# A change to a kernel

A Trainium2 kernel in raw Bass. Each change is traced through the code before it is run; then its result is given, and at the end why.

## The inputs

From the reference program:

~~~python
kernel_name = 'mk_xattn_seq_d1_seqx_r2_8eb94e'
_drawn_inputs = setup_inputs
def setup_inputs(seed: int=0):
    np.random.seed(seed)
    _w = jnp.asarray
    def _rec_inputs():
        import jax
        import jax.numpy as jnp
        _rk = jax.random.key(seed)
        x = -0.000125 + 0.9999 * jax.random.normal(jax.random.fold_in(_rk, 1), (16, 256, 1024), jnp.float32)
        _lenS = 256 - jax.random.randint(jax.random.fold_in(_rk, 7), (16,), 0, max(1, 256 // 4) + 1, jnp.int32)
        _lenS2 = 256 - jax.random.randint(jax.random.fold_in(_rk, 8), (16,), 0, max(1, 256 // 4) + 1, jnp.int32)
        _ctx_1024P = jax.random.normal(jax.random.fold_in(_rk, 11), (16, 16, 512), jnp.float32)
        _ctx_1024c = jax.random.dirichlet(jax.random.fold_in(_rk, 511), 0.3 * jnp.ones((16,), jnp.float32), (16, 256))
        _ctx_1024t = jnp.einsum('bsk,bkd->bsd', _ctx_1024c, _ctx_1024P)
        _ctx_1024t = _ctx_1024t * jax.lax.rsqrt(jnp.mean(jnp.square(_ctx_1024t)) + 1e-12) * 0.953939
        ctx_1024 = 4.13588e-05 + 0.999923 * (_ctx_1024t + 0.3 * jax.random.normal(jax.random.fold_in(_rk, 611), (16, 256, 512), jnp.float32))
        return (x, ctx_1024)
    x, ctx_1024 = _rec_inputs()
    def _L0_xattn_setup():
        import jax, jax.numpy as jnp
        import numpy as np
        EPS = 1e-06
        def _rmsnorm(x, w):
            var = jnp.mean(jnp.square(x), axis=-1, keepdims=True)
            return x * jax.lax.rsqrt(var + EPS) * w
        key = jax.random.key(seed)
        ks = jax.random.split(key, 6)
        B, N, M = (4, 2048, 1024)
        d_model, memory_dim = (1024, 512)
        hidden_states = jax.random.normal(ks[0], (B, N, d_model), dtype=jnp.float32)
        memory = jax.random.normal(ks[1], (B, M, memory_dim), dtype=jnp.float32)
        W_mem = jax.random.normal(ks[2], (d_model, memory_dim), dtype=jnp.float32) / np.sqrt(memory_dim)
        W_gate = jax.random.normal(ks[3], (d_model, 2 * d_model), dtype=jnp.float32) / np.sqrt(2 * d_model)
        b_gate = jax.random.normal(ks[4], (d_model,), dtype=jnp.float32) * 0.01
        norm_w = jnp.ones((d_model,), dtype=jnp.float32)
        return {'hidden_states': hidden_states, 'memory': memory, 'W_mem': W_mem, 'W_gate': W_gate, 'b_gate': b_gate, 'norm_w': norm_w}
    _L0_xattn_all = _L0_xattn_setup()
    _L0_xattn_in = {k: v for k, v in _L0_xattn_all.items() if k in ('W_mem', 'W_gate', 'b_gate', 'norm_w')}
    del _L0_xattn_all
    return {'x': x, 'ctx_1024': ctx_1024, 'L0_xattn_W_mem': _L0_xattn_in['W_mem'], 'L0_xattn_W_gate': _L0_xattn_in['W_gate'], 'L0_xattn_b_gate': _L0_xattn_in['b_gate'], 'L0_xattn_norm_w': _L0_xattn_in['norm_w']}
def setup_inputs(seed=0):
    import zlib
    import numpy as np
    out = dict(_drawn_inputs(seed))
    spreads = {'L0_xattn_norm_w': (1.0, 0.2)}
    factors = {'L0_xattn_b_gate': 50.264}
    for name, (base, spread) in spreads.items():
        noise = np.random.default_rng([zlib.crc32(name.encode()), seed]).standard_normal(out[name].shape)
        drawn = base * np.exp(spread * noise) if base else spread * noise
        out[name] = jnp.asarray(drawn.astype(out[name].dtype))
    for name, factor in factors.items():
        out[name] = (out[name] * factor).astype(out[name].dtype)
    return out
~~~

## The kernel

This version passes the check below. Parts that the changes do not touch are left out, as marked.

~~~python
from contextlib import ExitStack
from itertools import accumulate
import concourse.bass as bass
from concourse import mybir
F32 = mybir.dt.float32
F32R = mybir.dt.float32r
ACT = mybir.ActivationFunctionType
ALU = mybir.AluOpType
AX = mybir.AxisListType
PART = 128
BANK = 512
EPS = 1e-6
KB = 1024
N_PROD = 7
S2, S1, S3, S4 = 2, 3, 4, 5
T2, T1, T3, B22, T4 = 2, 3, 4, 5, 6
def build(nc, xr, xt, x, ct, c, wq_src, wt, g1, g2t, b_gate, norm_w, out):
    B = x.shape[0]
    N, D = 256, 1024
# ... lines 20 to 23 left out
    NR = 4
    SCALE = 1.0 / float(D) ** 0.5
    DMA = 16
    P7 = N_PROD
    with ExitStack() as ctx:
        def sem(name):
            return ctx.enter_context(nc.semaphore(name))
# ... lines 31 to 33 left out
        wbld = nc.dram_tensor("wb_low_spill", [2, N_PROD, PART, 2, BANK], F32).ap()
        arena = ctx.enter_context(nc.sbuf_tensor("arena", [PART, 207 * KB // 4], F32))
        base = nc.lookup_mloc(arena).addr
        def at(name, shape, dtype, kb):
            return nc.alloc_sbuf_tensor_at(name, shape, dtype, offset=base + int(kb * KB))
        def raw_low(name, shape, kb):
            return at(f"{name}_raw", shape, F32, kb), at(f"{name}_l", shape, F32R, kb)
# ... lines 41 to 45 left out
        g1_raw, g1_l = zip(*[raw_low(f"g1_{i}", [PART, 4, BANK], G1_AT[i] + 8) for i in range(P7)])
        b11_came = at("b11_came", [PART, 4, BANK], F32, G1_AT[6])
        t2_made = at("t2_made", [PART, 4, BANK], F32, G1_AT[4])
# ... lines 49 to 52 left out
        A21_AT = 121
        bias = at("bias", [PART, D], F32, 145)
# ... lines 55 to 59 left out
        xh = [at(f"xh{i}", [PART, 4, PART], F32R, 177 + 2 * i) for i in range(XH)]
        z = [at(f"z{p}", [PART, NB, D], F32, 185 + 8 * p) for p in range(2)]
        def quadrants(name, kb):
            return raw_low(name, [PART, 4, NR, PART], kb)
        r_a11, _ = quadrants("r_a11", 165)
# ... lines 65 to 67 left out
        r_a21, r_a21l = quadrants("r_a21", 121)
        r_a22, r_a22l = quadrants("r_a22", 113)
        r_s1, r_s2l = quadrants("r_s1", 137)
# ... lines 71 to 81 stand in the diff
        b22_raw, b22_l = zip(*[raw_low(f"b22_{s}", [PART, 2, 4, N], (1, 193)[s % 2]) for s in range(SB)])
        t1_raw, t1_l = raw_low("yt1", [PART, 2, 4, N], 17)
        t2_raw, t2_l = raw_low("yt2", [PART, 2, 4, N], 25)
        t4_raw, t4_l = raw_low("yt4", [PART, 2, 4, N], 65)
        WS_AT = {S2: 33, S1: 41, S3: 49, S4: 57}
        ws_h = {j: at(f"ws{j}_h", [PART, 4, N], F32R, WS_AT[j]) for j in WS_AT}
        ws = {j: raw_low(f"ws{j}", [PART, 4, N], WS_AT[j] + 4) for j in WS_AT}
        wq = [at(f"wq{i}", [PART, 4, N], F32, (201, 157, 185, 189)[i]) for i in range(4)]
        YH = 3
        yh = [at(f"yh{i}", [PART, 2, 4, N], F32R, 73 + 8 * i) for i in range(YH)]
        Y_SLOTS = 3
        y = [at(f"y{i}", [PART, 2, 2, N], F32, (105, 201, 145)[i]) for i in range(Y_SLOTS)]
        LOW_AT = [161 + 4 * i for i in range(8)] + [29, 145, 193, 197, 201, 77]
        HIGH_AT = [157, 109, 113, 117, 129, 133] + [33 + 4 * i for i in range(6)] + [137, 141]
        wb_h = [[at(f"wb{m}_{i}h", [PART, 2, BANK], F32R, HIGH_AT[2 * i + m]) for i in range(P7)] for m in range(2)]
        wb_l = [[at(f"wb{m}_{i}l", [PART, 2, BANK], F32R, LOW_AT[2 * i + m]) for i in range(P7)] for m in range(2)]
# ... lines 98 to 121 left out
        psum = ctx.enter_context(nc.psum_tensor("psum", [PART, 8, BANK], F32))
        def bank(i):
            return psum[:, i, :]
        HALF = [slice(BANK * h, BANK * h + BANK) for h in range(2)]
        r_first_in = [sem(f"r_first{c}_in") for c in range(2)]
# ... lines 127 to 136 stand in the diff
        zr_last = [sem(f"zr_last{j}_stored") for j in range(NR)]
        w_in = {q: sem(f"w{q[0]}{q[1]}_in") for q in W_ORDER}
        w_high, w_low = sem("w_high"), sem("w_low")
        x_in = [sem(f"x{p}_in") for p in range(2)]
        x_sum, x_high, x_low = sem("x_sum"), sem("x_high"), sem("x_low")
        gx_mm, gx_z = sem("gx_mm"), sem("gx_z")
        z_stored = [sem(f"z{p}_stored") for p in range(2)]
        b11_in, b21_in = sem("b11_in"), sem("b21_in")
        b12_in, b22_in = [sem(f"b12_{p}_in") for p in range(2)], [sem(f"b22_{p}_in") for p in range(2)]
        wq_in = [sem(f"wq{i}_in") for i in range(4)]
        ws_sum, ws_high, ws_low = sem("ws_sum"), sem("ws_high"), sem("ws_low")
# ... lines 148 to 154 stand in the diff
        wbh_in = [sem(f"wbh{i}_in") for i in range(P7)]
        wbl_in = [sem(f"wbl{i}_in") for i in range(P7)]
        yt_in, ct_in, c_in, norm_in = sem("yt_in"), sem("ct_in"), sem("c_in"), sem("norm_in")
        zb_in = [sem(f"zb{p}_in") for p in range(2)]
        xrow_in = [sem(f"xrow{nb}_in") for nb in range(NB)]
# ... lines 160 to 171 left out
        sq_done, guarded_done, rstd_done, row_done = (sem("sq_done"), sem("guarded_done"), sem("rstd_done"),
                                                      sem("row_done"))
# ... lines 174 to 182 stand in the diff
        def x_count(n):
            return n - X_FIRST + 5 * NR + 1
        def x_block(p, i):
            quad = {0: (slice(0, 4), slice(0, PART)), 1: (slice(4, 8), slice(0, PART)),
                    S3: (slice(0, 4), slice(PART, N)), 6: (slice(4, 8), slice(PART, N))}
# ... lines 188 to 190 left out
            j = {S1: 0, S2: 1, S4: 2}[i]
            return xsum_raw[p][j][:, :, :], xsum_l[p][j][:, :, :]
        def y_block(s, i):
            return {0: (b11_raw, b11_l), 1: (b21_raw, b21_l), T3: (b12_raw[s], b12_l[s]), B22: (b22_raw[s], b22_l[s]),
                    T1: (t1_raw, t1_l), T2: (t2_raw, t2_l), T4: (t4_raw, t4_l)}[i]
# ... lines 196 to 200 left out
        WP = [1, T2, T4, B22, T3, T1]
        WP_FROM = {1: [(1, 0)], B22: [(1, 1)], T1: [(0, 1), (0, 0)], T3: [(1, 1), (0, 1)],
                   T2: [(1, 1), (0, 1), (0, 0)], T4: [(1, 0)]}
# ... lines 204 to 210 stand in the diff
        def wp_direct(n):
# ... lines 212 to 220 stand in the diff
            return (NR if i in (0, 2, 4, 6) else 0) + j
        Y_ORDER = [0, 1, 2, 3, 4, 6, 5]
# ... lines 223 to 237 left out
        WS_CUT = {S1: 1, S2: 2, S3: 3, S4: 4}
        def ws_raw(j):
            return wq[1][:, :, :] if j == S1 else ws[j][0][:, :, :]
        block = ctx.enter_context(nc.Block())
        @block.sync
        def _(sp):
            def load_first(k):
                if k == 0:
                    for c in range(2):
                        sp.dma_start(r_a11[:, 0, 2 * c:2 * c + 2, :], xr[0][:, 0, 2 * c:2 * c + 2, :]
# ... lines 248 to 254 stand in the diff
                ks = slice(2 * h, 2 * h + 2)
                sp.dma_start(r_a12[:, ks, :, :], xr[1][:, ks, :, :]).then_inc(r12_in[h], DMA)
                sp.dma_start(g1_raw[T4][:, ks, :], g1[2][:, ks, :]).then_inc(g1_b21_in[h], DMA)
# ... lines 258 to 265 stand in the diff
                    sp.wait_ge(gx_z, NR * stage + j + 1)
                    sp.dma_start(zd[j][:, nb, HALF[h]], zr[place][j][:, :]).then_inc(signals[j], DMA)
            store_zr(1, 0, 0, 0, [zr_first] * NR)
            sp.wait_ge(gx_mm, 3 * NR)
# ... lines 270 to 276 stand in the diff
            def load_wq(q):
                kh, eh = ((0, 1), (1, 1), (0, 0), (1, 0))[q]
                sp.dma_start(wq[q][:, :, :], wq_src[kh, eh]).then_inc(wq_in[q], DMA)
            def load_x_block(s, kh, pair):
                dst, signal = {(0, 0): (b11_raw, b11_in), (1, 0): (b21_raw, b21_in),
                               (0, 1): (b12_raw[s], b12_in[s % 2]), (1, 1): (b22_raw[s], b22_in[s % 2])}[kh, pair]
                for j in range(2):
                    n = 2 * pair + j
                    src = g2t[n] if s == 0 else xt[4 * (s - 1) + n]
                    sp.dma_start(dst[:, j, :, :], src[:, 4 * kh:4 * kh + 4, :]).then_inc(signal, DMA)
            def k_quarter_stored(e, d):
                m = ((0, 0), (0, 1), (1, 1), (1, 0)).index((e, d))
# ... lines 289 to 310 stand in the diff
                if b + 2 < B:
                    sp.dma_start(xs_raw[b % 2][:, :, :], xt[b + 2]).then_inc(x_in[b % 2], DMA)
                n = b - WT_FROM
                if 0 <= n < N_WT:
                    store_wp(n)
# ... lines 316 to 319 left out
                if 0 <= n + 1 < N_WT:
                    load_wp(n + 1)
                elif n == N_WT:
                    sp.wait_ge(wp_stored, DMA * wp_stores_by[N_WT - 1])
# ... lines 324 to 335 left out
                sp.wait_ge(gx_z, P7 * (b + 1))
# ... lines 337 to 341 left out
            def load_wb_low(i, m):
                sp.dma_start(wb_l[m][i][:, :, :].bitcast(F32), wbld[m, i]).then_inc(wbl_in[i], DMA)
# ... lines 344 to 368 left out
            for s in range(SB - 1):
                if s >= 1:
                    sp.wait_ge(y_mm, 2 * P7 * s)
# ... lines 372 to 409 stand in the diff
            load_wb_high(1)
            load_wb_high(2)
# ... lines 412 to 414 left out
            load_wb_low(4, 0)
# ... lines 416 to 458 left out
            for n, q in enumerate((0, 2, 1)):
                nb, h = QUARTERS[q]
                sp.wait_ge(row_done, 2 * (B - 1) + n + 1)
                sp.dma_start(out[B - 1][:, nb, HALF[h]], xlast[:, nb, HALF[h]]).then_inc(out_done[nb], DMA)
# ... lines 463 to 465 left out
        def _(pool):
            pool.memset(ones[:, :], 1.0).then_inc(ident_done, 1)
            pool.memset(minus_half, -0.5).then_inc(ident_done, 1)
            pool.memset(eps, EPS).then_inc(ident_done, 1)
# ... lines 470 to 475 stand in the diff
                pool.tensor_tensor(guarded[:, nb:nb + 1], meansq[:, nb:nb + 1], eps, ALU.add).then_inc(guarded_done, 1)
                pool.wait_ge(guarded_done, done)
# ... lines 478 to 483 left out
            for nb in range(NB):
                pool.tensor_tensor(guarded[:, nb:nb + 1], part[:, nb:nb + 1], eps, ALU.add).then_inc(guarded_done, 1)
            pool.wait_ge(sq_q, 3)
            pool.wait_ge(guarded_done, 2 * B)
            pool.tensor_tensor(guarded[:, 0:1], part[:, 2:3], guarded[:, 0:1], ALU.add).then_inc(guarded_done, 1)
# ... lines 489 to 493 left out
        def _(act):
            def copy(dst, src):
                return nc.scalar.activation(dst, src, ACT.Copy)
            def first_high(k):
                if k == 0:
                    for c in range(2):
                        act.wait_ge(r_first_in[c], DMA)
                        copy(rh[:, 0, 2 * c:2 * c + 2, :], r_a11[:, 0, 2 * c:2 * c + 2, :]).then_inc(r_high, 1)
                    return
                act.wait_ge(r11_in[k], DMA)
                copy(rh[:, k, :, :], r_a11[:, k, :, :]).then_inc(r_high, 1)
                act.wait_ge(b11_in_k[k], DMA)
                copy(g1_h[0][:, k, :], b11_came[:, k, :]).then_inc(g1_high, 1)
            def second_high(h):
                ks = slice(2 * h, 2 * h + 2)
                act.wait_ge(g1_b21_in[h], DMA)
                copy(g1_h[1][:, ks, :], g1_raw[T4][:, ks, :]).then_inc(g1_high, 1)
# ... lines 511 to 514 left out
                    act.wait_ge(gx_mm, NR)
                copy(rh[:, ks, :, :], r_a12[:, ks, :, :]).then_inc(r_high, 1)
# ... lines 517 to 535 stand in the diff
                    act.wait_ge(gx_mm, NR * (stage - 1) + j + 1)
                elif j < 2:
# ... lines 538 to 544 left out
            def ws_cut_high(j):
                act.wait_ge(ws_sum, WS_SUM[j])
                if j == S1:
                    act.wait_ge(gx_mm, GX_LAST - P7 + 3)
                copy(ws_h[j][:, :, :], ws_raw(j)).then_inc(ws_high, 1)
            def x_cut_high(n):
# ... lines 551 to 553 left out
                else:
                    act.wait_ge(x_sum, 4 * (b - NR) + {S1: 1, S3: 2, S2: 3, S4: 4}[i])
                act.wait_ge(gx_mm, n - XH + 1)
# ... lines 557 to 567 stand in the diff
                second_high(h)
            for stage in range(2, P7):
                g1_cut_high(R_ORDER[stage])
                for j in range(NR):
                    r_cut_high(stage, j)
# ... lines 573 to 597 left out
            def y_copy(s, i):
# ... lines 599 to 603 left out
                elif slot == 1:
                    act.wait_ge(ws_sum, 4)
                elif slot == 2:
                    act.wait_ge(gx_z, GX_LAST)
# ... lines 608 to 624 left out
            def exps(b):
# ... lines 626 to 630 left out
                for nb in range(NB):
                    nc.scalar.activation(prob[:, nb, :], psum[:, 4, M * nb:M * nb + M], ACT.Exp,
                                         bias=negmax[:, nb:nb + 1], scale=SCALE,
# ... lines 634 to 637 left out
            ROWS = [slice(0, PART), slice(PART, N)]
# ... lines 639 to 689 left out
            def mem_copy(b, i):
                p = b % 2
                dst, bk = {0: (mem[:, 0, HALF[0]], p), 2: (mem[:, 0, HALF[1]], p), 3: (mem[:, 1, HALF[1]], 1 - p),
# ... lines 693 to 718 left out
            for b in range(B):
# ... lines 720 to 746 left out
                else:
# ... lines 748 to 760 left out
                    act.dma_start(out[B - 1][:, nb, HALF[h]], xlast[:, nb, HALF[h]]).then_inc(out_done[nb], DMA)
        @block.vector
        def _(dve):
            def low(dst, src, high):
                return nc.vector.tensor_tensor(dst, src, high.bitcast(F32), ALU.subtract)
            def first_low(k):
                if k == 0:
                    dve.wait_ge(b11_in_k[0], DMA)
                    nc.vector.tensor_copy(g1_h[0][:, 0, :], b11_came[:, 0, :]).then_inc(g1_first_high, 1)
                dve.wait_ge(r_high, k + 2)
                low(r_l11[:, k, :, :], r_a11[:, k, :, :], rh[:, k, :, :]).then_inc(r_low, 1)
                if k == 0:
                    dve.wait_ge(g1_first_high, 1)
                else:
                    dve.wait_ge(g1_high, k)
                low(g1_l[0][:, k, :], b11_came[:, k, :], g1_h[0][:, k, :]).then_inc(g1_low, 1)
            def second_low(h):
                ks = slice(2 * h, 2 * h + 2)
                dve.wait_ge(g1_high, 4 + h)
                low(g1_l[1][:, ks, :], g1_raw[T4][:, ks, :], g1_h[1][:, ks, :]).then_inc(g1_low, 1)
                dve.wait_ge(r_high, 6 + h)
                low(r_l12[:, ks, :, :], r_a12[:, ks, :, :], rh[:, ks, :, :]).then_inc(r_low, 1)
            def g1_cut(i):
# ... lines 784 to 827 stand in the diff
                if i == S1:
                    dve.wait_ge(gx_mm, NR)
                elif i == S2:
# ... lines 831 to 871 stand in the diff
                p = b % 2
                raw = xs_raw[p]
                s1, s2, s4 = (t[:, :, :] for t in xsum_raw[p])
                if j == 0:
# ... lines 876 to 880 left out
                    nc.vector.tensor_tensor(s1, raw[:, A21[0], A21[1]], raw[:, A22[0], A22[1]], ALU.add
                                            ).then_inc(x_sum, 1)
                elif j == 1:
                    nc.vector.tensor_tensor(raw[:, A21[0], A21[1]], raw[:, A11[0], A11[1]], raw[:, A21[0], A21[1]],
                                            ALU.subtract).then_inc(x_sum, 1)
                elif j == 2:
                    dve.wait_ge(x_sum, 4 * (b - NR) + 1)
                    nc.vector.tensor_tensor(s2, s1, raw[:, A11[0], A11[1]], ALU.subtract).then_inc(x_sum, 1)
                else:
                    dve.wait_ge(x_sum, 4 * (b - NR) + 3)
                    nc.vector.tensor_tensor(s4, raw[:, A12[0], A12[1]], s2, ALU.subtract).then_inc(x_sum, 1)
            def x_cut(n):
                b, i = n // P7, n % P7
                raw, lo = x_block(b % 2, i)
# ... lines 895 to 897 left out
                low(lo, raw, xh[n % XH][:, :, :]).then_inc(x_low, 1)
            def gx_out(b, i):
# ... lines 900 to 908 left out
                dst, bk, more = {0: (zp[:, 0, HALF[0]], b1, bias[:, HALF[0]]), 1: (zp[:, 0, HALF[0]], b2, None),
                                 2: (zp[:, 0, HALF[1]], b1, bias[:, HALF[1]]),
                                 3: (zp[:, 1, HALF[1]], b3, bias[:, HALF[1]]), 4: (zp[:, 1, HALF[1]], b1, None),
                                 5: (zp[:, 0, HALF[1]], b3, None), 6: (zp[:, 1, HALF[0]], b1, bias[:, HALF[0]])}[i]
                if more is None:
                    dve.wait_ge(gx_z, P7 * b + {1: 1, 4: 4, 5: 3}[i])
                    more = dst
                nc.vector.tensor_tensor(dst, bank(bk), more, ALU.add).then_inc(gx_z, 1)
            for j in range(4):
                x_sums(NR, j)
            for j, n in enumerate(range(X_FIRST, X_FIRST + XH)):
                x_cut(n)
# ... lines 921 to 928 stand in the diff
                else:
                    nc.vector.tensor_tensor(raw, raw, other, ALU.subtract).then_inc(wp_sum, 1)
# ... lines 931 to 937 stand in the diff
                low(w_rl[q][1][:, :, :], w_rl[q][0][:, :, :], w_h[q][:, :, :]).then_inc(w_low, 1)
            def y_sums(s, j):
# ... lines 940 to 944 left out
                if j == 0:
                    dve.wait_ge(b11_in, 2 * DMA * (s + 1))
                    dve.wait_ge(b12_in[p], 2 * DMA * (s // 2 + 1))
                    nc.vector.tensor_tensor(t1, b12, b11, ALU.subtract).then_inc(y_sum, 1)
                elif j == 1:
                    dve.wait_ge(b22_in[p], 2 * DMA * (s // 2 + 1))
                    dve.wait_ge(y_sum, 3 * s + Y_SUM[T1])
                    nc.vector.tensor_tensor(t2, b22, t1, ALU.subtract).then_inc(y_sum, 1)
                elif j == 2:
                    dve.wait_ge(b21_in, 2 * DMA * (s + 1))
                    dve.wait_ge(y_sum, 3 * s + Y_SUM[T2])
                    nc.vector.tensor_tensor(t4, b21, t2, ALU.subtract).then_inc(y_sum, 1)
                else:
                    nc.vector.tensor_tensor(b12, b22, b12, ALU.subtract).then_inc(y_t3, 1)
            def y_cut(n):
                s, i = n // P7, Y_ORDER[n % P7]
                raw, lo = y_block(s, i)
                dve.wait_ge(y_high, n + 1)
                if i in (1, T2):
                    dve.wait_ge(y_sum, 3 * s + Y_SUM[T4])
                elif i == B22:
                    dve.wait_ge(y_t3, s + 1)
                low(lo[:, :, :, :], raw[:, :, :, :], yh[n % YH][:, :, :, :]).then_inc(y_low, 1)
            a21, a22, a11, a12 = (t[:, :, :] for t in wq)
            def ws_sums(j):
                if j == S1:
                    dve.wait_ge(wq_in[0], DMA)
                    dve.wait_ge(wq_in[1], DMA)
                    nc.vector.tensor_tensor(ws_raw(S1), a21, a22, ALU.add).then_inc(ws_sum, 1)
                elif j == S2:
                    dve.wait_ge(wq_in[2], DMA)
                    dve.wait_ge(ws_sum, 1)
                    nc.vector.tensor_tensor(ws_raw(S2), ws_raw(S1), a11, ALU.subtract).then_inc(ws_sum, 1)
                elif j == S3:
                    nc.vector.tensor_tensor(ws_raw(S3), a11, a21, ALU.subtract).then_inc(ws_sum, 1)
# ... lines 980 to 988 left out
            def y_add(s, i):
                j, copied = {1: (0, 0), 4: (2, 4), 5: (1, 2)}[i]
                slot = y_slot(y_quarter(s, j))
                for et in range(2):
                    dst = y[slot][:, :, et, :]
# ... lines 994 to 1066 left out
            ROWS = [slice(0, PART), slice(PART, N)]
            def t_first(b):
                a11, a21 = t_full[:, 0:2, ROWS[0]], t_full[:, 0:2, ROWS[1]]
                a12, a22 = t_full[:, 2:4, ROWS[0]], t_full[:, 2:4, ROWS[1]]
# ... lines 1071 to 1139 left out
            def mem_add(b, i):
                p = b % 2
                dst, bk, copied, added = {1: (mem[:, 0, HALF[0]], 1 - p, 1, 1), 4: (mem[:, 1, HALF[1]], p, 3, 2),
# ... lines 1143 to 1146 left out
            def z_out(b, i):
                p = b % 2
                zp = zb[p]
                chain, other = 2 + p, 3 - p
                dst, bk, after = {0: (zp[:, 0, HALF[0]], chain, 0), 1: (zp[:, 0, HALF[0]], other, 1),
# ... lines 1152 to 1269 left out
        def _(pe):
# ... lines 1271 to 1278 left out
            for k in range(4):
                if k == 0:
                    pe.wait_ge(g1_first_high, 1)
# ... lines 1282 to 1290 left out
                    pe.wait_ge(g1_low, 1)
# ... lines 1292 to 1296 left out
                pe.wait_ge(g1_low, k + 1)
# ... lines 1298 to 1304 left out
            for h in range(2):
                pe.wait_ge(r_low, 5 + h)
                pe.wait_ge(g1_low, 5 + h)
# ... lines 1308 to 1315 left out
            for stage in range(2, P7):
                i = R_ORDER[stage]
# ... lines 1318 to 1324 stand in the diff
                    last.then_inc(gx_mm, 1)
            for n in range(X_FIRST, GX_LAST):
# ... lines 1327 to 1330 left out
                if i == 0:
                    pe.wait_ge(gx_z, P7 * (b - 1))
                if i in (2, 4, 5, 6):
                    pe.wait_ge(gx_z, P7 * b + {2: 1, 4: 3, 5: 4, 6: 5}[i])
# ... lines 1335 to 1492 left out
~~~

## The check

Each version is built for the chip and then run in the instruction-level simulator with its race detector on. The run must end, and the outputs must be finite and agree with the reference within bounds. A version can fail by a data race, a semaphore race, a deadlock, NaN or inf, wrong values, a read of memory that it has not written, or a refusal by the build. The simulator fills memory that was never written with NaN and refuses most reads of bytes that still belong to an earlier tile.

## Change 1, to the kernel above

~~~diff
--- before.py
+++ after.py
@@ -71,11 +71,11 @@
         rh = at("rh", [PART, 4, NR, PART], F32R, 177)
         zr = [[at(f"zr{c}_{j}", [PART, BANK], F32, (185, 187, 189, 191, 193, 195, 197, 199, 173, 175, 201, 203)[4 * c + j])
                for j in range(NR)] for c in range(3)]
-        WP_AT = [(A21_AT, A21_AT + 4, 201), (185, 157, 109)]
-        wp_raw, wp_l = zip(*[raw_low(f"wp{m}", [PART, 2, BANK], WP_AT[m][0]) for m in range(2)])
-        wp_other = [at(f"wp{m}_other", [PART, 2, BANK], F32, WP_AT[m][1]) for m in range(2)]
-        wp_h = [at(f"wp{m}_h", [PART, 2, BANK], F32R, WP_AT[m][2]) for m in range(2)]
-        wp_third = [at(f"wp{m}_third", [PART, 2, BANK], F32, WP_AT[m][2]) for m in range(2)]
+        WP_RAW_AT = [A21_AT, 185, 177]
+        wp_raws, wp_ls = zip(*[raw_low(f"wp{n}", [PART, 2, BANK], kb) for n, kb in enumerate(WP_RAW_AT)])
+        wp_other = [at(f"wp{m}_other", [PART, 2, BANK], F32, (A21_AT + 4, 157)[m]) for m in range(2)]
+        wp_h = [at(f"wp{m}_h", [PART, 2, BANK], F32R, (201, 109)[m]) for m in range(2)]
+        wp_third = [at(f"wp{m}_third", [PART, 2, BANK], F32, (201, 169)[m]) for m in range(2)]
         b11_raw, b11_l = raw_low("b11", [PART, 2, 4, N], A21_AT)
         b21_raw, b21_l = raw_low("b21", [PART, 2, 4, N], 9)
         b12_raw, b12_l = zip(*[raw_low(f"b12_{s}", [PART, 2, 4, N], (149, 161, 97, 149, 97)[s]) for s in range(SB)])
@@ -127,10 +127,11 @@
         r11_in = [None] + [sem(f"r11_{k}_in") for k in range(1, 4)]
         b11_in_k = [sem(f"g1_b11_{k}_in") for k in range(4)]
         r12_in, g1_b21_in = [sem(f"r12_{h}_in") for h in range(2)], [sem(f"g1_b21_{h}_in") for h in range(2)]
-        g1_b12_in, g1_b22_in, r21_in, r22_in = sem("g1_b12_in"), sem("g1_b22_in"), sem("r21_in"), sem("r22_in")
+        g1_b12_in, g1_b22_in = sem("g1_b12_in"), sem("g1_b22_in")
+        r21_in, r22_in = [sem(f"r21_{h}_in") for h in range(2)], [sem(f"r22_{h}_in") for h in range(2)]
         bias_in = sem("bias_in")
         ident_done = sem("ident_done")
-        g1_sum, g1_first_high = sem("g1_sum"), sem("g1_first_high")
+        g1_sum, g1_first_high, pool_sum = sem("g1_sum"), sem("g1_first_high"), sem("pool_sum")
         g1_high, g1_low = sem("g1_high"), sem("g1_low")
         r_sum, r_high, r_low, r_slice = sem("r_sum"), sem("r_high"), sem("r_low"), sem("r_slice")
         zr_first, zr_c12, zr_c22 = sem("zr_first_stored"), sem("zr_c12_stored"), sem("zr_c22_stored")
@@ -148,7 +149,7 @@
         y_sum, y_t3, y_high, y_low = sem("y_sum"), sem("y_t3"), sem("y_high"), sem("y_low")
         y_mm, y_copied, y_added = sem("y_mm"), sem("y_copied"), sem("y_added")
         y_stored = [sem(f"y{i}_stored") for i in range(Y_SLOTS)]
-        wp_in, wp_sum, wp_high, wp_low, wp_stored = (sem("wp_in"), sem("wp_sum"), sem("wp_high"), sem("wp_low"),
+        wp_in, wp_sum, wp_high, wp_low, wp_stored = ([sem(f"wp{n}_in") for n in range(3)], sem("wp_sum"), sem("wp_high"), sem("wp_low"),
                                                      sem("wp_stored"))
         wb0_in = [sem(f"wb0_{m}_in") for m in range(2)]
         wb0_high, wb0_low = sem("wb0_high"), sem("wb0_low")
@@ -174,9 +175,9 @@
         tanh_q, gm_q, f_q, sq_q = sem("tanh_q"), sem("gm_q"), sem("f_q"), sem("sq_q")
         fn_done, q_scaled = sem("fn_done"), sem("q_scaled")
         R_ORDER = [0, 1, 3, 2, 5, 4, 6]
-        G1_SUM = {T1: 1, T2: 2, T3: 3, T4: 4}
+        P_SUM = {S1: 1, "T2": 2, "T3": 3, S3: 4, "T4": 5}
         G1_CUT = {0: 4, 1: 6, T1: 7, T2: 8, B22: 9, T3: 10, T4: 11}
-        R_SUM = {S1: 1, S2: 2, S4: 3, S3: 4}
+        R_SUM = {S1: 1, S2: 2, S4: 3}
         R_RAW = {S1: r_s1, S2: r_s2, S4: r_a12, S3: r_a21, 6: r_a22}
         R_LOW = {S1: r_l11, S2: r_s2l, S4: r_a12l, S3: r_a21l, 6: r_a22l}
         X_FIRST = P7 * NR
@@ -204,7 +205,6 @@
         WP_SUMS = {1: 0, B22: 0, T1: 1, T3: 1, T2: 2, T4: 1}
         wp_blocks = [(m, i) for m in range(2) for i in WP]
         wp_sums_by = list(accumulate(WP_SUMS[i] for _, i in wp_blocks))
-        wp_loads_by = list(accumulate(len(WP_FROM[i]) * (1, 2)[m] for m, i in wp_blocks))
         N_WP, N_WT = len(wp_blocks), len(WP)
         WT_FROM = 6
         K_AT = {(s, q): N_WT + n for n, (s, q) in enumerate((s, q) for s in (1, 2, 3) for q in (3, 6))}
@@ -212,9 +212,16 @@
             m, i = wp_blocks[n]
             return m == 1 and i in (1, 2, 3)
         wp_stores_by = list(accumulate(1 if wp_direct(n) else 2 for n in range(N_WP)))
+        def wp_place(n):
+            return 0 if n < N_WT else 1 + n % 2
+        def wp_raw(n):
+            return wp_raws[wp_place(n)]
+        def wp_loads(n):
+            return sum(len(WP_FROM[i]) * (1, 2)[m] for k, (m, i) in enumerate(wp_blocks[:n + 1])
+                       if wp_place(k) == wp_place(n))
         def wp_source(n):
             m, i = wp_blocks[n]
-            return (wp_other[m] if i == T2 else wp_raw[m])[:, :, :]
+            return (wp_other[m] if i == T2 else wp_raw(n))[:, :, :]
         def gx_banks(b):
             return (0, 1, 2) if b % 2 == 0 else (4, 5, 6)
         def r_bank(j, i):
@@ -248,7 +255,8 @@
                                      ).then_inc(r_first_in[c], DMA)
                 else:
                     sp.dma_start(r_a11[:, k, :, :], xr[0][:, k, :, :]).then_inc(r11_in[k], DMA)
-                    sp.dma_start(b11_came[:, k, :], g1[0][:, k, :]).then_inc(b11_in_k[k], DMA)
+                    if k >= 2:
+                        sp.dma_start(b11_came[:, k, :], g1[0][:, k, :]).then_inc(b11_in_k[k], DMA)
             for k in range(4):
                 load_first(k)
             for h in range(2):
@@ -258,8 +266,10 @@
             sp.dma_start(bias[:, :], b_gate.rearrange("(a d) -> a d", a=1).to_broadcast((PART, D))
                          ).then_inc(bias_in, DMA)
             sp.dma_start(g1_raw[T3][:, :, :], g1[1]).then_inc(g1_b12_in, DMA)
-            sp.dma_start(r_a21[:, :, :, :], xr[2]).then_inc(r21_in, DMA)
-            sp.dma_start(r_a22[:, :, :, :], xr[3]).then_inc(r22_in, DMA)
+            for h in range(2):
+                js = slice(2 * h, 2 * h + 2)
+                sp.dma_start(r_a21[:, :, js, :], xr[2][:, :, js, :]).then_inc(r21_in[h], DMA)
+                sp.dma_start(r_a22[:, :, js, :], xr[3][:, :, js, :]).then_inc(r22_in[h], DMA)
             sp.dma_start(g1_raw[B22][:, :, :], g1[3]).then_inc(g1_b22_in, DMA)
             def store_zr(stage, place, nb, h, signals):
                 for j in range(NR):
@@ -270,7 +280,7 @@
             sp.dma_start(xs_raw[0][:, :, :], xt[NR]).then_inc(x_in[0], DMA)
             store_zr(4, 1, 0, 1, [zr_c12] * NR)
             sp.wait_ge(gx_mm, 5 * NR)
-            sp.wait_ge(r_sum, R_SUM[S3])
+            sp.wait_ge(pool_sum, P_SUM[S3])
             sp.dma_start(xs_raw[1][:, :, :], xt[NR + 1]).then_inc(x_in[1], DMA)
             store_zr(5, 2, 1, 1, [zr_c22] * NR)
             store_zr(6, 0, 1, 0, zr_last)
@@ -289,22 +299,29 @@
                 sp.wait_ge(y_stored[y_slot(m)], 2 * DMA * (m // Y_SLOTS + 1))
             def load_wp(n):
                 m, i = wp_blocks[n]
-                if n >= 1:
+                if m == 0 and n >= 1:
                     sp.wait_ge(wp_stored, DMA * wp_stores_by[n - 1])
-                for (e, d), place in zip(WP_FROM[i], (wp_raw[m], wp_other[m], wp_third[m])):
+                elif n >= N_WT + 2:
+                    if wp_direct(n - 2):
+                        sp.wait_ge(wp_low, n - 1)
+                    else:
+                        sp.wait_ge(wp_stored, DMA * wp_stores_by[n - 2])
+                    if len(WP_FROM[i]) > 1:
+                        sp.wait_ge(wp_sum, wp_sums_by[n - 1])
+                for (e, d), place in zip(WP_FROM[i], (wp_raw(n), wp_other[m], wp_third[m])):
                     if m == 0:
-                        sp.dma_start(place[:, :, :], wt[:, 2 * e:2 * e + 2, HALF[d]]).then_inc(wp_in, DMA)
+                        sp.dma_start(place[:, :, :], wt[:, 2 * e:2 * e + 2, HALF[d]]).then_inc(wp_in[wp_place(n)], DMA)
                     else:
                         k_quarter_stored(e, d)
                         for half in range(2):
                             sp.dma_start(place[:, :, N * half:N * half + N], yd[2 * d + half][:, 2 * e:2 * e + 2, :]
-                                         ).then_inc(wp_in, DMA)
+                                         ).then_inc(wp_in[wp_place(n)], DMA)
             def store_wp(n):
                 m, i = wp_blocks[n]
                 sp.wait_ge(wp_low, n + 1)
                 sp.dma_start(wbhd[m, i], wp_h[m][:, :, :].bitcast(F32)).then_inc(wp_stored, DMA)
                 if not wp_direct(n):
-                    sp.dma_start(wbld[m, i], wp_l[m][:, :, :].bitcast(F32)).then_inc(wp_stored, DMA)
+                    sp.dma_start(wbld[m, i], wp_ls[wp_place(n)][:, :, :].bitcast(F32)).then_inc(wp_stored, DMA)
             for b in range(NR, B):
                 if b < B - 1:
                     sp.wait_ge(gx_mm, P7 * (b + 1))
@@ -372,38 +389,45 @@
                     store_y(s - 1, 1)
                 load_x_block(s + 1, 0, 1)
                 load_x_block(s + 1, 1, 1)
+                if s == 1:
+                    sp.wait_ge(ws_sum, 4)
+                    sp.wait_ge(ws_low, WS_CUT[S1])
+                    load_wp(K_AT[1, 3])
+                    load_wp(K_AT[1, 6])
+                elif s >= 2:
+                    store_wp(K_AT[s - 1, 6])
+                    if s == 2:
+                        load_wp(K_AT[2, 6])
                 sp.wait_ge(y_mm, 2 * P7 * s + 2)
                 load_x_block(s + 1, 0, 0)
                 sp.wait_ge(y_mm, 2 * P7 * s + 4)
                 load_x_block(s + 1, 1, 0)
-                if s == 1:
-                    sp.wait_ge(ws_sum, 4)
-                    sp.wait_ge(ws_low, WS_CUT[S1])
-                elif s >= 2:
-                    store_wp(K_AT[s - 1, 6])
-                if s >= 1:
-                    load_wp(K_AT[s, 3])
                 store_y(s, 0)
-                if s == 1:
-                    for i in (1, 2):
-                        load_wb_low(i, 0)
-                elif s == 2:
-                    k_quarter_stored(0, 0)
+                if s == 2:
+                    load_wb_low(1, 0)
                     sp.dma_start(wb0_raw[0][:, :, :], wt[:, 0:2, HALF[0]]).then_inc(wb0_in[0], DMA)
                     for half in range(2):
                         sp.dma_start(wb0_raw[1][:, :, N * half:N * half + N], yd[half][:, 0:2, :]
                                      ).then_inc(wb0_in[1], DMA)
                 if s >= 1:
                     store_wp(K_AT[s, 3])
-                    load_wp(K_AT[s, 6])
+                if s == 3:
+                    load_wp(K_AT[3, 6])
                 store_y(s, 2)
+                if s == 1:
+                    load_wp(K_AT[2, 3])
                 store_y(s, 3)
+                if s == 2:
+                    load_wp(K_AT[3, 3])
+                elif s == 3:
+                    sp.wait_ge(wp_stored, DMA * wp_stores_by[N_WP - 2])
+                    load_wb_low(3, 0)
             s, done = SB - 1, 2 * P7 * (SB - 1)
             sp.wait_ge(y_mm, done)
             store_y(s - 1, 1)
             load_yt(0)
             store_wp(N_WP - 1)
-            load_wb_low(3, 0)
+            load_wb_low(2, 0)
             sp.wait_ge(y_mm, done + 2)
             sp.dma_start(ct_raw[:, :, :], ct[0]).then_inc(ct_in, DMA)
             sp.wait_ge(wp_stored, DMA * wp_stores_by[N_WP - 1])
@@ -470,6 +494,22 @@
             pool.wait_ge(ident_done, 3)
             pool.affine_select(ident[:, :], ones[:, :], [[-1, PART]], ALU.is_equal, 0.0, base=0,
                                channel_multiplier=1).then_inc(ident_done, 1)
+            pool.wait_ge(r21_in[1], DMA)
+            pool.wait_ge(r22_in[1], DMA)
+            pool.tensor_tensor(r_s1[:, :, 2:4, :], r_a21[:, :, 2:4, :], r_a22[:, :, 2:4, :], ALU.add).then_inc(pool_sum, 1)
+            pool.wait_ge(g1_b22_in, DMA)
+            pool.wait_ge(g1_sum, 1)
+            pool.tensor_tensor(t2_made[:, :, :], g1_raw[B22][:, :, :], g1_raw[T2][:, :, :], ALU.subtract
+                               ).then_inc(pool_sum, 1)
+            pool.tensor_tensor(g1_raw[T3][:, :, :], g1_raw[B22][:, :, :], g1_raw[T3][:, :, :], ALU.subtract
+                               ).then_inc(pool_sum, 1)
+            pool.wait_ge(r_sum, R_SUM[S1])
+            pool.wait_ge(pool_sum, P_SUM[S1])
+            pool.tensor_tensor(r_a21[:, :, :, :], r_a11[:, :, :, :], r_a21[:, :, :, :], ALU.subtract).then_inc(pool_sum, 1)
+            pool.wait_ge(g1_low, G1_CUT[1])
+            pool.wait_ge(pool_sum, P_SUM["T2"])
+            pool.tensor_tensor(g1_raw[T4][:, :, :], g1_raw[T4][:, :, :], t2_made[:, :, :], ALU.subtract
+                               ).then_inc(pool_sum, 1)
             def root(b, nb):
                 done = 2 * b + nb + 1
                 pool.wait_ge(sq_done, done)
@@ -517,19 +557,21 @@
             def g1_cut_high(i):
                 if i == B22:
                     act.wait_ge(g1_b22_in, DMA)
-                else:
-                    act.wait_ge(g1_sum, G1_SUM[i])
-                if i == T4:
-                    act.wait_ge(g1_sum, G1_SUM[T1])
-                elif i == T3:
-                    act.wait_ge(g1_sum, G1_SUM[T4])
+                elif i == T1:
+                    act.wait_ge(g1_sum, 1)
+                elif i == T2:
+                    act.wait_ge(pool_sum, P_SUM["T2"])
+                else:
+                    act.wait_ge(pool_sum, P_SUM["T4"])
                     act.wait_ge(g1_low, G1_CUT[T2])
                 src = t2_made if i == T2 else g1_raw[T2] if i == T1 else g1_raw[i]
                 copy(g1_h[i][:, :, :], src[:, :, :]).then_inc(g1_high, 1)
             def r_cut_high(stage, j):
                 i = R_ORDER[stage]
                 if i == 6:
-                    act.wait_ge(r22_in, DMA)
+                    act.wait_ge(r22_in[j // 2], DMA)
+                elif i == S3 or (i == S1 and j >= 2):
+                    act.wait_ge(pool_sum, P_SUM[i])
                 else:
                     act.wait_ge(r_sum, R_SUM[i])
                 if stage > 2:
@@ -557,11 +599,14 @@
                 copy(xh[n % XH][:, :, :], x_block(b % 2, i)[0]).then_inc(x_high, 1)
             def wp_cut_high(n):
                 m, i = wp_blocks[n]
-                act.wait_ge(wp_in, DMA * wp_loads_by[n])
+                act.wait_ge(wp_in[wp_place(n)], DMA * wp_loads(n))
                 if WP_SUMS[i]:
                     act.wait_ge(wp_sum, wp_sums_by[n])
+                if n > N_WT:
+                    act.wait_ge(wp_stored, DMA * wp_stores_by[n - 1])
                 copy(wp_h[m][:, :, :], wp_source(n)).then_inc(wp_high, 1)
-            act.dma_start(b11_came[:, 0, :], g1[0][:, 0, :]).then_inc(b11_in_k[0], DMA)
+            for k in range(2):
+                act.dma_start(b11_came[:, k, :], g1[0][:, k, :]).then_inc(b11_in_k[k], DMA)
             for k in range(4):
                 first_high(k)
             for h in range(2):
@@ -784,44 +829,30 @@
                 dve.wait_ge(g1_high, G1_CUT[i] - 1)
                 src = t2_made if i == T2 else g1_raw[T2] if i == T1 else g1_raw[i]
                 if i == B22:
-                    dve.wait_ge(g1_sum, G1_SUM[T3])
+                    dve.wait_ge(pool_sum, P_SUM["T3"])
                 elif i == T2:
                     dve.wait_ge(g1_low, G1_CUT[T1])
                 low(g1_l[i][:, :, :], src[:, :, :], g1_h[i][:, :, :]).then_inc(g1_low, 1)
-            def g1_sums(i):
-                if i == T1:
-                    dve.wait_ge(g1_b12_in, DMA)
-                    nc.vector.tensor_tensor(g1_raw[T2][:, :, :], g1_raw[T3][:, :, :], b11_came[:, :, :], ALU.subtract
-                                            ).then_inc(g1_sum, 1)
-                elif i == T2:
-                    dve.wait_ge(g1_b22_in, DMA)
-                    dve.wait_ge(g1_sum, G1_SUM[T1])
-                    nc.vector.tensor_tensor(t2_made[:, :, :], g1_raw[B22][:, :, :], g1_raw[T2][:, :, :], ALU.subtract
-                                            ).then_inc(g1_sum, 1)
-                elif i == T3:
-                    nc.vector.tensor_tensor(g1_raw[T3][:, :, :], g1_raw[B22][:, :, :], g1_raw[T3][:, :, :],
-                                            ALU.subtract).then_inc(g1_sum, 1)
-                else:
-                    dve.wait_ge(g1_sum, G1_SUM[T2])
-                    nc.vector.tensor_tensor(g1_raw[T4][:, :, :], g1_raw[T4][:, :, :], t2_made[:, :, :], ALU.subtract
-                                            ).then_inc(g1_sum, 1)
+            def g1_t1():
+                dve.wait_ge(g1_b12_in, DMA)
+                nc.vector.tensor_tensor(g1_raw[T2][:, :, :], g1_raw[T3][:, :, :], b11_came[:, :, :], ALU.subtract
+                                        ).then_inc(g1_sum, 1)
             def r_sums(i):
                 s1, s2, a11, a12, a21, a22 = (t[:, :, :, :] for t in (r_s1, r_s2, r_a11, r_a12, r_a21, r_a22))
                 if i == S1:
-                    dve.wait_ge(r21_in, DMA)
-                    dve.wait_ge(r22_in, DMA)
-                    nc.vector.tensor_tensor(s1, a21, a22, ALU.add).then_inc(r_sum, 1)
+                    dve.wait_ge(r21_in[0], DMA)
+                    dve.wait_ge(r22_in[0], DMA)
+                    nc.vector.tensor_tensor(s1[:, :, 0:2, :], a21[:, :, 0:2, :], a22[:, :, 0:2, :], ALU.add
+                                            ).then_inc(r_sum, 1)
                 elif i == S2:
                     dve.wait_ge(gx_mm, 2 * NR)
                     dve.wait_ge(r_sum, R_SUM[S1])
+                    dve.wait_ge(pool_sum, P_SUM[S1])
                     nc.vector.tensor_tensor(s2, s1, a11, ALU.subtract).then_inc(r_sum, 1)
-                elif i == S4:
+                else:
                     dve.wait_ge(r_low, 6)
                     dve.wait_ge(r_sum, R_SUM[S2])
                     nc.vector.tensor_tensor(a12, a12, s2, ALU.subtract).then_inc(r_sum, 1)
-                else:
-                    dve.wait_ge(r_sum, R_SUM[S1])
-                    nc.vector.tensor_tensor(a21, a11, a21, ALU.subtract).then_inc(r_sum, 1)
             def r_cut(stage, j):
                 i = R_ORDER[stage]
                 dve.wait_ge(x_high, NR * (stage - 2) + j + 1)
@@ -831,41 +862,42 @@
                     dve.wait_ge(x_low, NR)
                 elif i == 6:
                     dve.wait_ge(r_sum, R_SUM[S1])
+                    dve.wait_ge(pool_sum, P_SUM[S1])
                 low(R_LOW[i][:, :, j, :], R_RAW[i][:, :, j, :], xh[j][:, :, :]).then_inc(x_low, 1)
             def r_out(stage, j):
                 i = R_ORDER[stage]
                 first, c12, c22 = (zr[c][j][:, :] for c in range(3))
                 dve.wait_ge(gx_mm, NR * stage + j + 1)
-                if stage == 0:
+                if i == 1:
                     dve.wait_ge(bias_in, DMA)
                 elif i == 6:
                     dve.wait_ge(zr_first, DMA * NR)
-                dst, more = {0: (first, bias[:, HALF[0]]), 1: (first, None), 3: (c22, bias[:, HALF[1]]),
+                dst, more = {0: (first, None), 1: (first, bias[:, HALF[0]]), 3: (c22, bias[:, HALF[1]]),
                              2: (c12, bias[:, HALF[1]]), 5: (c12, None), 4: (c22, None), 6: (first, bias[:, HALF[0]])}[i]
                 if more is None:
-                    dve.wait_ge(gx_z, NR * {1: 0, 5: 3, 4: 2}[i] + j + 1)
+                    dve.wait_ge(gx_z, NR * {0: 0, 5: 3, 4: 2}[i] + j + 1)
                     more = dst
                 nc.vector.tensor_tensor(dst, bank(r_bank(j, i)), more, ALU.add).then_inc(gx_z, 1)
             for k in range(4):
                 first_low(k)
             for h in range(2):
                 second_low(h)
+            g1_t1()
+            r_sums(S1)
+            g1_cut(T1)
+            for j in range(NR):
+                r_out(1, j)
+                r_cut(2, j)
             for j in range(NR):
                 r_out(0, j)
-            for stage in range(2, P7):
+            for stage in range(3, P7):
                 i = R_ORDER[stage]
-                if i in (S1, S2):
-                    g1_sums((T1, T2)[i == S2])
-                elif i == S4:
-                    g1_sums(T3)
-                if i != 6:
+                if i in (S2, S4):
                     r_sums(i)
                 g1_cut(i)
                 for j in range(NR):
                     r_cut(stage, j)
                     r_out(stage - 1, j)
-                if i == S4:
-                    g1_sums(T4)
             A11, A12, A21, A22 = ((slice(0, 4), slice(0, PART)), (slice(4, 8), slice(0, PART)),
                                   (slice(0, 4), slice(PART, N)), (slice(4, 8), slice(PART, N)))
             def x_sums(b, j):
@@ -921,8 +953,8 @@
                 r_out(P7 - 1, j)
             def wp_sums(n, j):
                 m = wp_blocks[n][0]
-                raw, other, third = wp_raw[m][:, :, :], wp_other[m][:, :, :], wp_third[m][:, :, :]
-                dve.wait_ge(wp_in, DMA * wp_loads_by[n])
+                raw, other, third = wp_raw(n)[:, :, :], wp_other[m][:, :, :], wp_third[m][:, :, :]
+                dve.wait_ge(wp_in[wp_place(n)], DMA * wp_loads(n))
                 if j == 1:
                     dve.wait_ge(wp_sum, wp_sums_by[n] - 1)
                     nc.vector.tensor_tensor(other, raw, third, ALU.add).then_inc(wp_sum, 1)
@@ -931,7 +963,7 @@
             def wp_cut(n):
                 m, i = wp_blocks[n]
                 dve.wait_ge(wp_high, n + 1)
-                dst = wb_l[m][i] if wp_direct(n) else wp_l[m]
+                dst = wb_l[m][i] if wp_direct(n) else wp_ls[wp_place(n)]
                 low(dst[:, :, :], wp_source(n), wp_h[m][:, :, :]).then_inc(wp_low, 1)
             def w_cut(q):
                 dve.wait_ge(w_high, W_ORDER.index(q) + 1)
@@ -1318,7 +1350,7 @@
                 pe.wait_ge(g1_low, G1_CUT[i])
                 for j in range(NR):
                     pe.wait_ge(x_low, NR * (stage - 2) + j + 1)
-                    pe.wait_ge(gx_z, NR * {3: 1, 2: 0, 5: 2, 4: 3, 6: 5}[i] + j + 1)
+                    pe.wait_ge(gx_z, NR * {3: 0, 2: 1, 5: 2, 4: 3, 6: 5}[i] + j + 1)
                     for k in range(4):
                         last = three(bank(r_bank(j, i)), xh[j][:, k, :], R_LOW[i][:, k, j, :], g1_h[i][:, k, :],
                                      g1_l[i][:, k, :], k == 0 and i == 3, k == 3)
~~~

### Trace

**Step 1. Hunks in order.**
- Addresses: weight-product raws at 121, 185, 177; `wp_third[1]` moves from 109 to 169.
- Semaphores: `r21_in`, `r22_in` per half; `wp_in` per place; `pool_sum` new.
- Tables: `P_SUM` replaces `G1_SUM`; `R_SUM` loses S3; `wp_place`, `wp_raw`, `wp_loads` are new.
- SP: B11 slice 1 moves to ACT; a21/a22 load in halves; the xs_raw[1] load waits on `pool_sum`; `load_wp`, `store_wp` and the wb-low loads move.
- Pool: five `tensor_tensor` operations.
- ACT: `g1_cut_high`, `r_cut_high`, `wp_cut_high` wait differently.
- DVE: T2, T3, T4, S3 and half of S1 leave; `r_out(1)` precedes `r_out(0)`.
- PE: `gx_z` table becomes `{3: 0, 2: 1, ...}`.

**Step 2. Indices.** `S2, S1, S3, S4 = 2, 3, 4, 5` and `T2, T1, T3, B22, T4 = 2, 3, 4, 5, 6`. With `R_ORDER = [0, 1, 3, 2, 5, 4, 6]`, the stages from 2 on are S1/T1, S2/T2, S4/B22, S3/T3, 6/T4. `P_SUM` keys 3 and 4 are the only integers looked up, by `P_SUM[i]` for S1 and S3.

**Step 3. Pool S1.** DVE writes `r_s1[:, :, 0:2, :]` after `r21_in[0]`, `r22_in[0]`; Pool writes `2:4` after index 1 of each. The bytes are disjoint. ACT reads j=0,1 after `r_sum` 1 and j=2,3 after `pool_sum` 1. S2 waits for both sums. The stage-6 low that overwrites a22 also waits for both. Operands are fp32 SBUF, so the Trainium skill's bar on Pool touching PSUM is not met.

**Step 4. Pool T2 and T3.** T2 waits for B22 and `g1_sum` 1, then fills `t2_made` (bytes at `G1_AT[4]`). T3 overwrites B12 in place; its other reader, `g1_t1`, is finished by that same `g1_sum`. Can DVE destroy B22 first? `g1_cut(B22)` waits `P_SUM["T3"]`. Can the T2 low overwrite T1's value while Pool reads it? That low follows ACT's T2 copy, which waits `pool_sum` 2.

**Step 5. Pool S3 and T4.** S3 rewrites all of a21 after `r_sum` 1 and `pool_sum` 1, so both S1 halves have read it. T4 waits `g1_low` 6, after `second_low`, and `pool_sum` 2 for `t2_made`. ACT then writes `g1_h[T3]` at `G1_AT[4]`, if that is its base, only after `pool_sum` 5 and `g1_low` 8: the Pool T4 read and the DVE T2 low are over. The base line is left out, but the waits cover that overlap.

The xs_raw[1] load waits only for `pool_sum` 4, where it once implied S2 and S4 too. Its `gx_mm` 5*NR means stages 3 and 4 ran, so S2 and S4 are done.

**Step 6. Reversed outputs.** `r_bank`: product 0 is in banks 4..7, product 1 in 0..3. For j=0, `r_out(1,0)` waits `gx_mm` 5, adds bias to bank 0, and makes `gx_z` 1; the four stage-1 outputs are 1..4. `r_out(0,0)` then waits `gx_z` 1, adds bank 4 and makes 5; j=3 makes 8. Stage 2 reuses bank j after `gx_z` j+1, the right event. Stage 3 accumulates onto product 0 in bank 4+j after `gx_z` 4+j+1, so product 0 was read alone. Later stages keep counts 9 onward. `store_zr(1, ...)` waits 5+j: the finished sum. `bias_in` is waited at i=1, which is now first.

**Step 7. Does the start deadlock?** DVE: `g1_t1`, S1, then `g1_cut(T1)` waits `g1_high` 6 (3+2 earlier copies, then T1, which needs only `g1_sum` 1). `r_out(1,0)` needs stages 0 and 1, whose lows are issued earlier. `r_cut(2,j)` needs ACT's S1 copy, hence Pool's half, which needs only DMA. Pool's T4 needs `g1_low` 6, reached before that. ACT's T3 copy then needs `g1_low` 8, produced in stage 3. The printed waits form no cycle.

**Step 8. Weight-product slots.** For m=1, n=6..11 are 1, T2, T4, B22, T3, T1. Places alternate: 6, 8, 10 at 185; 7, 9, 11 at 177. Load counts are 2, 4, 8 on place 1 and 6, 8, 12 on place 2, which `wp_loads` gives. The direct lows go to 173 (n=6), 181 (n=7), 189 (n=11), clear of 177..181 and 185..189.

Load 8 waits `wp_low` 7, load 9 `wp_low` 8: the sources are direct, so raw is free. Load 10 waits for store 8 and `wp_sum` 8; running sums are 5, 7, 8, 8, 9, 10, so T4's read of `wp_other` is past. Load 11 waits for store 9 and sum 9.

**Step 9. A semaphore race?** Load 11 waits for `wp_stored` through 9 after `store_wp(10)` has been issued. Could store 10's partial increments fill the count? The Trainium skill warns that increments of two DMAs in flight on one semaphore can do that. Store 10 waits `wp_low` 11, which follows ACT's copy 10, which waited `wp_stored` through 9. The count was full before store 10 started. The same chain protects `wp_h[1]`, rewritten only after store n-1.

**Step 10. Times of SP moves.** At s=1 loads 6 and 7 come after `y_mm` 14 and `store_y(0,1)`. The s=0 quarters they need were therefore issued; `ws_sum` 4 and `ws_low` 1 free wq. Bytes 177 belong to `xh`, last read by gx matmuls ahead of y; 169 begins where `b12[1]` (161..169) ends. Other holders of these addresses may sit in left-out lines. `store_wp(7)` at s=2 waits for cut 7 before x block (3,0,0) loads. K_AT labels that cut (1,6), but its position in the DVE loop is left out.

The dropped `k_quarter_stored(0, 0)` before the wb0 load: load 7 (T2 uses (0,0)) already made SP wait for it.

**Step 11. wb-low loads.** `wb_l[0][1]` is at 169: loaded at s=2 after `store_wp(7)` saw `wp_low` 8, so `wp_third` was read. `wb_l[0][3]` at 185: after `wp_stored` through 10, the last user of place 1. `wb_l[0][2]` at 177: after `store_wp(11)` saw `wp_low` 12; n=11 is direct, so nothing reads 177 later.

**Step 12. Forecast.** No fault is found. The riskiest new access is the refilling of 177 and 185 by loads 8 to 11, closed by `sp.wait_ge(wp_low, n - 1)` and `sp.wait_ge(wp_stored, DMA * wp_stores_by[n - 2])` together with ACT's new wait. The residue is addresses and loop positions in left-out lines. A pass is expected.

Verdict before the run: it passes the check (chance of passing: 84 in 100).

### Result

The version passed the check. It also gave the right result on a Trainium2 chip.

## Why change 1 passed

A near version failed with a semaphore race:

~~~text
SemaphoreRace: Activation (I-1475) waits for semaphore $174 wp_in >= 192, which can be met by SP (I-444) (incremented it to 176), SP (I-445) (incremented it to 192) and also by SP (I-453) (incremented it to 272), SP (I-454) (incremented it to 288): on hardware the wait may pass after either.
~~~

From that version to this one (the hunks that bear on the fault; 2 others are left out):

~~~diff
--- before.py
+++ after.py
@@ -150,5 +150,5 @@
         y_mm, y_copied, y_added = sem("y_mm"), sem("y_copied"), sem("y_added")
         y_stored = [sem(f"y{i}_stored") for i in range(Y_SLOTS)]
-        wp_in, wp_sum, wp_high, wp_low, wp_stored = (sem("wp_in"), sem("wp_sum"), sem("wp_high"), sem("wp_low"),
+        wp_in, wp_sum, wp_high, wp_low, wp_stored = ([sem(f"wp{n}_in") for n in range(3)], sem("wp_sum"), sem("wp_high"), sem("wp_low"),
                                                      sem("wp_stored"))
         wb0_in = [sem(f"wb0_{m}_in") for m in range(2)]
@@ -206,5 +206,4 @@
         wp_blocks = [(m, i) for m in range(2) for i in WP]
         wp_sums_by = list(accumulate(WP_SUMS[i] for _, i in wp_blocks))
-        wp_loads_by = list(accumulate(len(WP_FROM[i]) * (1, 2)[m] for m, i in wp_blocks))
         N_WP, N_WT = len(wp_blocks), len(WP)
         WT_FROM = 6
@@ -214,6 +213,11 @@
             return m == 1 and i in (1, 2, 3)
         wp_stores_by = list(accumulate(1 if wp_direct(n) else 2 for n in range(N_WP)))
+        def wp_place(n):
+            return 0 if n < N_WT else 1 + n % 2
         def wp_raw(n):
-            return wp_raws[0 if n < N_WT else 1 + n % 2]
+            return wp_raws[wp_place(n)]
+        def wp_loads(n):
+            return sum(len(WP_FROM[i]) * (1, 2)[m] for k, (m, i) in enumerate(wp_blocks[:n + 1])
+                       if wp_place(k) == wp_place(n))
         def wp_source(n):
             m, i = wp_blocks[n]
@@ -307,10 +311,10 @@
                 for (e, d), place in zip(WP_FROM[i], (wp_raw(n), wp_other[m], wp_third[m])):
                     if m == 0:
-                        sp.dma_start(place[:, :, :], wt[:, 2 * e:2 * e + 2, HALF[d]]).then_inc(wp_in, DMA)
+                        sp.dma_start(place[:, :, :], wt[:, 2 * e:2 * e + 2, HALF[d]]).then_inc(wp_in[wp_place(n)], DMA)
                     else:
                         k_quarter_stored(e, d)
                         for half in range(2):
                             sp.dma_start(place[:, :, N * half:N * half + N], yd[2 * d + half][:, 2 * e:2 * e + 2, :]
-                                         ).then_inc(wp_in, DMA)
+                                         ).then_inc(wp_in[wp_place(n)], DMA)
             def store_wp(n):
                 m, i = wp_blocks[n]
@@ -596,5 +600,5 @@
             def wp_cut_high(n):
                 m, i = wp_blocks[n]
-                act.wait_ge(wp_in, DMA * wp_loads_by[n])
+                act.wait_ge(wp_in[wp_place(n)], DMA * wp_loads(n))
                 if WP_SUMS[i]:
                     act.wait_ge(wp_sum, wp_sums_by[n])
@@ -951,5 +955,5 @@
                 m = wp_blocks[n][0]
                 raw, other, third = wp_raw(n)[:, :, :], wp_other[m][:, :, :], wp_third[m][:, :, :]
-                dve.wait_ge(wp_in, DMA * wp_loads_by[n])
+                dve.wait_ge(wp_in[wp_place(n)], DMA * wp_loads(n))
                 if j == 1:
                     dve.wait_ge(wp_sum, wp_sums_by[n] - 1)
~~~

The version holds at the place where two weight-product loads are now in flight together. At `s == 1`, SP issues `load_wp(K_AT[1, 3])` (n=6) and then `load_wp(K_AT[1, 6])` (n=7), and neither takes a branch in `load_wp` that waits for an earlier weight-product block; `k_quarter_stored` makes them wait only for the stored y quarters they read.

With a single `wp_in`, cumulative loads are 10 after n=5, 12 after n=6 and 18 after n=7, that is 192 and 288. The near version's message says exactly that: `wp_in >= 192` can be met by the increments to 176 and 192, which by these counts are n=6's two DMAs, and also by those to 272 and 288, the last two of n=7's six. A count of 192 need not mean that block 6 landed.

Here `.then_inc(wp_in[wp_place(n)], DMA)` and `wp_loads(n)` separate them: n=6 waits for 32 on place 1, n=7 for 96 on place 2. Reuse is ordered: load 8 first waits `wp_low` 7, which follows ACT's wait for load 6; load 9 waits `wp_low` 8; loads 10 and 11 wait for store 8 and store 9.

The deciding rule, one semaphore per in-flight DMA slot where a wait counts only one slot's DMAs and those of another in flight can fill that count, comes from the Trainium skill's DMA page and agrees with the message.

The trace in hindsight. Steps 8 and 9 come nearest the deciding point. Step 8 recounts `wp_in` per place (2, 4, 8 and 6, 8, 12) and the reuse waits, all correct. Step 9 applies the partial-increment rule, but to `wp_stored` only. No step asks why loads 6 and 7 need separate `wp_in` semaphores, and Step 12 names the refills as the main risk instead, so the real risk was closed only in part.



Step 5 partly supposes the base of `g1_h[T3]`, and Step 10 leaves the address holders and the DVE loop position to left-out lines. The pass settles these for the checker, and the chip run gave the right result.

To carry over. When a change lets a second DMA group start before the first group's wait has passed, check whether both increment one semaphore. If so, and a wait counts only the first group while the second group's increments are ordered neither after that wait nor after the increments it counted, give each in-flight slot its own semaphore and recount every wait per slot.
